# A change to a kernel

A Trainium2 kernel in raw Bass. Each change is traced through the code before it is run; then its result is given, and at the end why.

## The inputs

From the reference program:

~~~python
kernel_name = 'mk_rec_standalone_d1_rec_r8_d56f49'
~~~

The reference program's inputs, by name, type and shape:

~~~text
r_feature_vals: float32 [1024, 39]
r_feature_ids: int32 [1024, 39]
L0_rec_emb: float32 [125000, 16]
L0_rec_bias_emb: float32 [125000, 1]
L0_rec_cin_W0: float32 [200, 1521]
L0_rec_cin_b0: float32 [200]
L0_rec_cin_W1: float32 [200, 3900]
L0_rec_cin_b1: float32 [200]
L0_rec_cin_W2: float32 [200, 3900]
L0_rec_cin_b2: float32 [200]
L0_rec_dnn_W0: float32 [400, 624]
L0_rec_dnn_b0: float32 [400]
L0_rec_dnn_W1: float32 [400, 400]
L0_rec_dnn_b1: float32 [400]
L0_rec_fc_W: float32 [1, 800]
L0_rec_fc_b: float32 [1]
~~~

## The kernel

This version passes the check below. Parts that the changes do not touch are left out, as marked.

~~~python
from contextlib import ExitStack
import concourse.bass as bass
from concourse import mybir
P = 128
BATCH = 1024
FIELDS = 39
DIM = 16
VOCAB = 125000
EMB_COLS = DIM + 1
OUTS = 200
HID = 100
DNN = 400
TILES = BATCH // P
CHUNKS = TILES * DIM
SHIFTS = FIELDS // 2 + 1
PAIRS = SHIFTS * FIELDS
K_LAYER = [PAIRS, HID * FIELDS, HID * FIELDS]
KT = [-(-(k + 1) // P) for k in K_LAYER]
COL0 = [2 * OUTS * sum(KT[:n]) for n in range(3)]
QUARTER = 32
H_QUARTER = HID // 4
Q_COLS = QUARTER * KT[1]
GROUP = 4
DENSE_K = [FIELDS * DIM, DNN]
ROWS = [[P] * k for k in KT] + [[min(P, k - t) for t in range(0, k, P)] for k in DENSE_K]
FIRST, SECOND = 3, 4
DKT = len(ROWS[FIRST]) + len(ROWS[SECOND])
# ... lines 28 to 33 left out
H_MAIN = 96
M_MAIN = 31
# ... lines 36 to 38 left out
BLOCK_M = 8
LAST_T = KT[1] - 1
SPARE = 24
L0_ROWS = 3 * FIELDS
# ... lines 43 to 46 left out
PRING, DRING, BANKS = 3, 4, 3
# ... lines 48 to 53 left out
def present(i):
    if not isinstance(i, int):
        return (0, 1, 2)
    return tuple(n for n in range(3) if 0 <= i + 1 - n <= LAST)
def step_order(i):
    return [g for g in ORDER if layer_of(*g) in present(i)]
def p_num(i, k):
    if not isinstance(i, int):
        return i * 6 + k
    first = {-1: 0, 0: 2, CHUNKS - 1: 6 * (CHUNKS - 1) - 2, CHUNKS: 6 * CHUNKS - 6}
    return first.get(i, 6 * i) + k
# ... lines 65 to 74 left out
def some(n):
    return not isinstance(n, int) or n > 0
def rec_kernel(nc, x_store, vals, ids, table, w0_ab, w0_ba, w1, w2, d0, d0_b, d1, d1_b, fc_w, fc_b, out):
    with ExitStack() as ctx:
        def sb(name, shape, dt):
            return ctx.enter_context(nc.sbuf_tensor(name, shape, dt))
        def sem(name):
            return ctx.enter_context(nc.semaphore(name))
# ... lines 83 to 85 left out
        prod_p = sb("prod_p", [P, PRING, GROUP * P], F32)
# ... lines 87 to 94 left out
        idi = sb("idi", [P, TILES * FIELDS], I32)
# ... lines 96 to 101 left out
        hrep_s = [sb("hrep_s1", [P, P], F32), sb("hrep_s2", [P, P], F32)]
# ... lines 103 to 109 left out
        odd = [None, sb("odd1", [P, 3, OUTS], F32), sb("odd2", [P, 3, OUTS], F32)]
        idf = prod_p[:, 0, 0:TILES * FIELDS]
        neg = prod_p[:, 1, 0:TILES * FIELDS]
        both = xrep[:].rearrange("p b t n -> p (b t n)")
        raw0 = [both[:, n * KT[0] * OUTS:(n + 1) * KT[0] * OUTS].rearrange("p (k o) -> p k o", o=OUTS)
# ... lines 115 to 117 left out
        at = COL0[1] + DKT * 2 * DNN
# ... lines 119 to 131 left out
        D_PIECES = [(0, 3, D0_AT), (3, NK, D0_AT + 3 * DNN), (NK, NK + 2, 0), (NK + 2, DKT, 3 * BLOCK_M * P)]
# ... lines 133 to 137 left out
        hrep = [ctx.enter_context(nc.psum_tensor(f"hrep{n + 1}", [P, 4, P], F32)) for n in range(2)]
        prod_d = [ctx.enter_context(nc.psum_tensor(f"prod_d{n}", [P, GROUP * P], F32)) for n in range(BANKS)]
        def dram(name, shape):
            return nc.dram_tensor(name, shape, F32, kind="Internal").ap()
        xs = dram("xs", (CHUNKS, M_ALL, P))
        xe = dram("xe", (CHUNKS, QUARTER, 6, P))
        lin_ab = dram("lin_ab", (KT[0] * P, OUTS))
        lin_ba = dram("lin_ba", (KT[0] * P, OUTS))
        lin = [None, dram("lin1", (HID * FIELDS, OUTS)), dram("lin2", (HID * FIELDS, OUTS))]
        dense_in = x_store.rearrange("a b -> (a b)").rearrange("(k r n) -> k r n", k=TILES, n=P)
        s_small = sem("small_loaded")
        s_fc = sem("fc_loaded")
        s_lin = [sem(f"weights_in_rows{n}") for n in range(3)]
        s_w = [sem(f"weights_loaded{n}") for n in range(3)]
        s_pad = sem("pads_set")
# ... lines 153 to 156 left out
        s_one = sem("ones_stored")
        s_ids = sem("ids_step")
# ... lines 159 to 164 left out
        s_xs = sem("inputs_stored")
        s_xe = sem("input_extras_stored")
        s_l0x = sem("layer0_inputs_loaded")
        s_xblk = [sem(f"input_block{n}_loaded") for n in range(4)]
        s_prod_p = sem("p_products")
        s_prod_d = sem("d_products")
# ... lines 171 to 173 left out
        s_lo_d = sem("d_low")
# ... lines 175 to 181 left out
        s_hrep = [sem("h1_spread"), sem("h2_spread")]
# ... lines 183 to 202 left out
        def weights(layer):
            return W[:, COL0[layer]:COL0[layer] + KT[layer] * 2 * OUTS].rearrange(
                "p (k two o) -> p k two o", two=2, o=OUTS)
        def raw_weights(layer, a, b):
            if layer == 0:
                return raw0[0][:, a:b, :]
            if a >= ODD:
                return odd[layer][:, a - ODD:b - ODD, :]
            return weights(layer)[:, a:b, 1, :].bitcast(F32)
        ODD = KT[1] - 3
# ... lines 213 to 272 stand in the diff
                for q in range(4):
                    for j, n in ((0, QUARTER), (1, M_ALL - QUARTER)):
                        sp.dma_start(
                            xs[bass.ds(tile * DIM, DIM), QUARTER * j:QUARTER * j + n,
                               QUARTER * q:QUARTER * (q + 1)].rearrange("d c b -> c d b"),
                            xt[QUARTER * q:QUARTER * q + n, :, j, :]).then_inc(s_xs, 16)
            def spread_inputs(tile):
                sp.wait_ge(s_xs, tile * 128 + 128)
                waited()
# ... lines 282 to 296 stand in the diff
                for j in range(3):
                    x = field_rows(c, 0, M_ALL)
                    sp.dma_start(l0x[FIELDS * j:FIELDS * (j + 1), 0, :],
                                 bass.AP(tensor=x.tensor, offset=x.offset, ap=[[P, FIELDS], [1, P]])).then_inc(
                                     s_l0x, 16)
                    x = field_rows(c, KT[0] * j, FIELDS)
                    sp.dma_start(l0x[FIELDS * j:FIELDS * (j + 1), 1:L0_SLOTS, :],
                                 bass.AP(tensor=x.tensor, offset=x.offset,
                                         ap=[[P, FIELDS], [P, KT[0]], [1, P]])).then_inc(s_l0x, 16)
            def load_block(c, buf, e):
                n = min(BLOCK_M, M_MAIN - BLOCK_M * e)
                t0 = BLOCK_M * e
                sp.dma_start(xrep[0:H_MAIN, buf, t0:t0 + n, :].rearrange("p t n -> p (t n)"),
                             field_rows(c, t0, n).partition_broadcast(H_MAIN)).then_inc(s_xblk[e], 16)
                if e < 3:
                    sp.dma_start(xrep[H_MAIN:P, buf, t0:t0 + BLOCK_M, :].rearrange("p t n -> p (t n)"),
                                 field_rows(c, M_MAIN, BLOCK_M).partition_broadcast(QUARTER)).then_inc(
                                     s_xblk[e], 16)
                else:
                    sp.dma_start(xrep[H_MAIN:P, buf, SPARE:SPARE + 6, :],
                                 xe[bass.ds(c, 1), :, :, :].squeeze(0)).then_inc(s_xblk[e], 16)
            def step(i, buf):
                if not isinstance(i, int) or i + 2 <= LAST:
                    sp.wait_ge(s_prod_p, p_num(i, 1) + 1)
                    waited()
                    load_layer0(i + 2)
                full = 2 in present(i)
                if full:
                    sp.wait_ge(s_prod_d, d_num(i, 7) + 1)
                    waited()
                load_block(i + 1, buf, 1)
                if full:
                    sp.wait_ge(s_prod_d, d_num(i, 9) + 1)
                    waited()
                load_block(i + 1, buf, 2)
                if full:
                    sp.wait_ge(s_prod_p, p_num(i, 5) + 1)
                    waited()
                load_block(i + 1, buf, 0)
                if full:
# ... lines 337 to 358 stand in the diff
            with sp.Fori(0, TILES - 1) as k:
                for j in range(DIM):
                    if j == 9:
                        store_inputs(k + 1)
                    if j == 10:
                        spread_inputs(k + 1)
                    if j == 12:
                        sp.wait_ge(s_xe, (k + 2) * (16 * XE_DMAS))
                        waited()
                    step(k * DIM + (j + 2), (j + 1) % 2)
            for i in range(2 + DIM * (TILES - 1), LAST):
                step(i, (i + 1) % 2)
            sp.dma_start(dense_bias[:, 0:DNN], d0_b.partition_broadcast(P)).then_inc(s_dbias, 16)
            sp.dma_start(dense_bias[:, DNN:2 * DNN], d1_b.partition_broadcast(P)).then_inc(s_dbias, 16)
            whole, rest = DENSE_K[0] // P, DENSE_K[0] % P
            def load_dense(tile):
                to = dx[tile].rearrange("p (t n) -> p t n", n=P)
                sp.dma_start(to[:, 0:whole, :],
                             dense_in[tile, 0:whole * P, :].rearrange("(t p) n -> p t n", p=P)).then_inc(s_dx[tile], 16)
                sp.dma_start(to[0:rest, whole, :], dense_in[tile, whole * P:DENSE_K[0], :]).then_inc(s_dx[tile], 16)
# ... lines 379 to 381 left out
            for a, b, at in D_PIECES[0:2]:
                sp.dma_start(dense_raw(a, b, at), d0[:, a:b, :]).then_inc(s_draw[0], 16)
            sp.wait_ge(s_prod_p, p_num(LAST, 5) + 1)
            sp.wait_ge(s_prod_d, d_num(LAST, 11) + 1)
            for a, b, at in D_PIECES[2:4]:
                sp.dma_start(dense_raw(a, b, at), d1[:, a - NK:b - NK, :]).then_inc(s_draw[1], 16)
            sp.wait_ge(s_prod_p, p_num(CHUNKS, 5) + 1)
# ... lines 389 to 395 left out
        def _(pool):
            def waited():
                pool.sem_inc(s_mark, 1)
            def copy_idx(tile, nth):
                nc.gpsimd.tensor_copy(idx[:], idi[:, bass.ds(tile * FIELDS, FIELDS)]).then_inc(s_idx, 1)
                pool.wait_ge(s_idx, nth)
                waited()
            def gather(m):
                nc.gpsimd.indirect_dma_start(
                    out=raw[:, m * EMB_COLS:(m + 1) * EMB_COLS], out_offset=None, in_=table,
                    in_offset=bass.IndirectOffsetOnAxis(ap=idx[:, m:m + 1], axis=0)).then_inc(s_gather, 16)
            def scale(tile, reuse):
# ... lines 408 to 412 left out
                rows = raw[:].rearrange("p (m d) -> p d m", d=EMB_COLS)
                v = val[:, bass.ds(tile * FIELDS, FIELDS)]
                more = M_ALL - FIELDS
                nc.gpsimd.tensor_tensor(xin[:, :, 0:FIELDS], rows[:, 0:DIM, :],
                                        v.unsqueeze(1).broadcast_to([P, DIM, FIELDS]), ALU.mult).then_inc(s_xin, 1)
                nc.gpsimd.tensor_tensor(xin[:, :, FIELDS:M_ALL], rows[:, 0:DIM, 0:more],
                                        v[:, 0:more].unsqueeze(1).broadcast_to([P, DIM, more]),
                                        ALU.mult).then_inc(s_xin, 1)
                nc.gpsimd.tensor_tensor(fbias[:, bass.ds(tile * FIELDS, FIELDS)], rows[:, DIM, :], v,
                                        ALU.mult).then_inc(s_xin, 1)
                pool.wait_ge(s_xin, 3 * tile + 3)
                waited()
            def product(i, par, k):
                n, layer, tiles = p_num(i, k), layer_of("P", k), tiles_of("P", k)
# ... lines 427 to 436 stand in the diff
                to = prod_p[:, p_slot(i, k), 0:count * P].rearrange("p (t n) -> p t n", n=P)
                if layer == 0:
                    one, many = l0x[:, 0, :], l0x[:, 1 + a:1 + a + count, :]
                else:
                    one, many = hrep_s[layer - 1][:], xrep[:, (par + layer - 1) % 2, a:a + count, :]
                nc.gpsimd.tensor_tensor(to, one.unsqueeze(1).broadcast_to([P, count, P]), many,
                                        ALU.mult).then_inc(s_prod_p, 1)
            def low(i, k):
                n, slot, cols = p_num(i, k), p_slot(i, k), len(tiles_of("P", k)) * P
                pool.wait_ge(s_hi_p, n + 1)
                nc.gpsimd.tensor_tensor(xlo_p[:, slot, 0:cols], prod_p[:, slot, 0:cols],
# ... lines 448 to 456 stand in the diff
                        product(i + 1, 1 - par, ahead)
                    low(i, k)
            FREE_AT = 7
            def gathers(j):
                for m in range(FIELDS):
                    if m * (DIM - 1) // FIELDS == (j - FREE_AT - 1) % DIM:
                        gather(m)
# ... lines 464 to 466 left out
                                    pattern=[[-1, P]], channel_multiplier=1).then_inc(s_ident, 1)
            pool.wait_ge(s_ids, 4)
            copy_idx(0, 1)
            for m in range(FIELDS):
                gather(m)
# ... lines 472 to 484 stand in the diff
                    if j == FREE_AT:
                        scale(k + 1, True)
                        copy_idx((k + 2) % TILES, k + 3)
                    step(k * DIM + (j + 2), j % 2, 0)
            for i in range(2 + DIM * (TILES - 1), CHUNKS):
                step(i, i % 2, p_groups(i + 1)[0] if i < LAST else None)
            product(CHUNKS, 0, p_groups(CHUNKS)[0])
            step(CHUNKS, 0, None)
            pool.wait_ge(s_lo_p, p_num(CHUNKS, 5) + 1)
            nc.gpsimd.memset(prod_p[:, 0:2, DNN:GROUP * P], 0.0).then_inc(s_dpad, 1)
            def dense_weights_low(n):
                a, b, at = D_PIECES[n]
                pool.wait_ge(s_dwhi, n + 1)
                nc.gpsimd.tensor_tensor(dense_w[:, a:b, 1, :], dense_raw(a, b, at),
# ... lines 499 to 509 left out
        def _(pe):
# ... lines 511 to 513 left out
            def multiply(i, kind, g):
                layer, tiles = layer_of(kind, g), tiles_of(kind, g)
                c = i + 1 - layer
                if kind == "P":
                    pe.wait_ge(s_lo_p, p_num(i, g) + 1)
# ... lines 519 to 522 left out
                first, last = (kind, g) in (("P", 0), ("D", 0), ("D", 6)), (kind, g) in (("P", 1), ("P", 3), ("D", 11))
                if first and some(c):
                    pe.wait_ge((s_hbuf[0], s_hbuf[1], s_dot[2])[layer], c)
                if first and isinstance(i, int) and c == 0:
                    pe.wait_ge(s_wlo, W_DONE[layer])
                for n, t in enumerate(tiles):
# ... lines 529 to 531 left out
                    if layer > 0 and t == LAST_T:
# ... lines 533 to 535 left out
                        mm = split_tile(acc[layer], hi, lo, w, start, end)
                mm.then_inc(done, 1)
            def turn(l, c, i):
                pe.wait_ge(s_hbuf[l], c + 1)
                if not isinstance(c, int) or c > 0:
                    pe.wait_ge(s_prod_d, d_num(i, 5 + 6 * l) + 1)
# ... lines 542 to 557 stand in the diff
            step(0)
            step(1)
            with pe.Fori(2, LAST - 1) as i:
                step(i)
            step(LAST - 1)
            step(LAST)
            step(CHUNKS)
            def dense_first(tile):
# ... lines 566 to 569 left out
                for t, rows in enumerate(ROWS[FIRST]):
                    hi, lo = dx_hi[s][0:rows, t * P:(t + 1) * P], dx_lo[s][0:rows, t * P:(t + 1) * P]
                    whi, wlo = dense_w[0:rows, t, 0, :], dense_w[0:rows, t, 1, :]
# ... lines 573 to 584 left out
            def dense_second(tile):
                bank, s = hrep[tile % 2][:].rearrange("p s n -> p (s n)"), tile % 2
# ... lines 587 to 589 left out
                for t, rows in enumerate(ROWS[SECOND]):
                    hi, lo = dh_hi[s][0:rows, t * P:(t + 1) * P], dh_lo[s][0:rows, t * P:(t + 1) * P]
                    whi, wlo = dense_w[0:rows, NK + t, 0, :], dense_w[0:rows, NK + t, 1, :]
# ... lines 593 to 602 left out
                if tile >= 2:
                    dense_second(tile - 2)
                if tile >= 1:
                    dense_turn(tile - 1)
            dense_turn(TILES - 1)
            dense_second(TILES - 2)
# ... lines 609 to 614 stand in the diff
                else:
                    act.wait_ge(s_w[layer], 16 * W_DMAS[layer])
                for a, b in PIECES[layer]:
                    nc.scalar.activation(weights(layer)[:, a:b, 0, :], raw_weights(layer, a, b),
                                         ACT.Copy).then_inc(s_whi, 1)
            def high(i, kind, g):
                cols = len(tiles_of(kind, g)) * P
                if kind == "P":
                    n, slot = p_num(i, g), p_slot(i, g)
                    act.wait_ge(s_prod_p, n + 1)
                    if some(n - (PRING - 1)):
                        act.wait_ge(s_mm_p, n - (PRING - 1))
                    nc.scalar.activation(xhi_p[:, slot, 0:cols], prod_p[:, slot, 0:cols], ACT.Copy).then_inc(s_hi_p, 1)
                else:
                    n, slot = d_num(i, g), d_slot(i, g)
                    act.wait_ge(s_prod_d, n + 1)
                    if some(n - (DRING - 1)):
                        act.wait_ge(s_mm_d, n - (DRING - 1))
                    nc.scalar.activation(xhi_d[:, slot, 0:cols], prod_d[d_bank(i, g)][:, 0:cols],
                                         ACT.Copy).then_inc(s_hi_d, 1)
            def low_copy(layer, c, i):
                if layer == 2:
                    act.wait_ge(s_mm_d, d_num(i, 11) + 1)
                else:
                    act.wait_ge(s_mm_p, p_num(i, 1 + 2 * layer) + 1)
                if some(c):
                    act.wait_ge(s_acc[layer], c)
                nc.scalar.activation(acc_lo[:, layer, :], acc[layer][:, OUTS:2 * OUTS],
                                     ACT.Copy).then_inc(s_acclo[layer], 1)
            def take(l, c):
                act.wait_ge(s_dot[l], c + 1)
                if some(c):
                    act.wait_ge(s_turn[l], c)
                nc.scalar.activation(hbuf[l][:, 0:H_MAIN], acc[l][:, 0:H_MAIN], ACT.Relu)
                nc.scalar.activation(hbuf[l][:, H_MAIN:P].rearrange("p (j i) -> p j i", i=4),
                                     acc[l][:, H_MAIN:HID].unsqueeze(1).broadcast_to([P, 8, 4]),
                                     ACT.Relu).then_inc(s_hbuf[l], 1)
            def spread(l, c, i):
                act.wait_ge(s_turn[l], c + 1)
# ... lines 654 to 674 stand in the diff
                        spread(1, i - 1, i - 1)
                    if (kind, g) == ("D", 4) and 0 in layers:
                        low_copy(0, i + 1, i)
                    if (kind, g) == ("P", 3) and layers == (0, 1):
                        take(0, i + 1)
                        spread(0, i + 1, i)
                    if (kind, g) == ("D", 6) and 0 in layers:
                        take(0, i + 1)
                    if (kind, g) == ("D", 8) and 1 in layers:
                        low_copy(1, i, i)
                    if (kind, g) == ("D", 9) and 0 in layers:
                        spread(0, i + 1, i)
                    if (kind, g) == ("D", 10) and 1 in layers:
                        take(1, i)
                    if (kind, g) == ("D", 8) and layers == (2,):
                        dense_weights_high(0)
                    if (kind, g) == ("P", 5) and layers == (2,):
                        dense_weights_high(1)
                if layers == (0,):
                    low_copy(0, i + 1, i)
                    take(0, i + 1)
                    spread(0, i + 1, i)
                if layers == (0, 1):
                    low_copy(1, i, i)
                    take(1, i)
            def dense_weights_high(n):
                a, b, at = D_PIECES[n]
                act.wait_ge(s_draw[n // 2], 32)
                act.wait_ge(s_mm_p, p_num(LAST, 3) + 1)
                nc.scalar.activation(dense_w[:, a:b, 0, :], dense_raw(a, b, at), ACT.Copy).then_inc(s_dwhi, 1)
            def dense_high(tile):
                act.wait_ge(s_dx[tile], 32)
# ... lines 707 to 715 stand in the diff
            with act.Fori(2, LAST - 1) as i:
                step(i)
            step(LAST - 1)
            step(LAST)
            step(CHUNKS)
            dense_high(0)
# ... lines 722 to 724 left out
            low_copy(2, LAST, CHUNKS)
            dense_high(2)
            act.wait_ge(s_dpad, 1)
            for tile in range(TILES):
# ... lines 729 to 731 left out
                nc.scalar.activation(dense_h[tile % 2][:, 0:DNN], acc[tile % 2][:, 0:DNN], ACT.Relu).then_inc(s_dh, 1)
                if tile + 3 < TILES:
                    dense_high(tile + 3)
                act.wait_ge(s_dt, tile + 1)
                if tile >= 2:
                    act.wait_ge(s_db, tile - 1)
# ... lines 738 to 743 stand in the diff
                nc.vector.memset(odd[layer][H_MAIN:P, 0, :], 0.0)
            for buf in range(2):
                nc.vector.memset(xrep[H_MAIN:P, buf, LAST_T, :], 1.0)
            assert 2 * KT[0] * OUTS <= LAST_T * P
            for l in range(2):
                nc.vector.memset(hrep[l][H_MAIN:P, 1, :], 1.0)
# ... lines 750 to 763 stand in the diff
                    dve.wait_ge(s_xs, tile * 128)
                nc.vector.transpose(xt[:].rearrange("p d j s -> p (d j) s"),
                                    xin[:].rearrange("p d (j s) -> p (d j) s", s=QUARTER)).then_inc(s_xt, 1)
            def split_weights(layer):
                for n, (a, b) in enumerate(PIECES[layer]):
                    done = W_DONE[layer] - len(PIECES[layer]) + n + 1
                    dve.wait_ge(s_whi, done)
                    src, hi, lo = raw_weights(layer, a, b), weights(layer)[:, a:b, 0, :], weights(layer)[:, a:b, 1, :]
                    if layer > 0 and a == ODD:
                        nc.vector.tensor_tensor(lo[64:P, 2, :], hi[64:P, 2, :].bitcast(F32),
                                                hi[64:P, 2, :].bitcast(F32), ALU.subtract)
                        nc.vector.tensor_tensor(lo[0:64, 2, :], src[0:64, 2, :], hi[0:64, 2, :].bitcast(F32),
                                                ALU.subtract)
                        src, hi, lo = src[:, 0:2, :], hi[:, 0:2, :], lo[:, 0:2, :]
                    nc.vector.tensor_tensor(lo, src, hi.bitcast(F32), ALU.subtract).then_inc(s_wlo, 1)
# ... lines 779 to 785 stand in the diff
                    dve.wait_ge(s_lo_d, n - (BANKS - 1))
                a, count = tiles[0], len(tiles)
                to = prod_d[d_bank(i, d)][:, 0:count * P].rearrange("p (t n) -> p t n", n=P)
                if d % 6 == 5:
                    h = hrep[layer - 1][:, 1:1 + count, :]
                else:
                    h = hrep[layer - 1][:, 3 - d % 6 // 2 if d % 6 < 4 else 0, :].unsqueeze(1).broadcast_to(
                        [P, count, P])
                nc.vector.tensor_tensor(to, h, xrep[:, (par + layer - 1) % 2, a:a + count, :],
                                        ALU.mult).then_inc(s_prod_d, 1)
            def low(i, d):
                n, slot, bank = d_num(i, d), d_slot(i, d), prod_d[d_bank(i, d)]
                count = len(tiles_of("D", d))
# ... lines 799 to 806 left out
            def evacuate(layer, c):
                dve.wait_ge(s_acclo[layer], c + 1)
                nc.vector.tensor_tensor(acc[layer][:, 0:OUTS], acc[layer][:, 0:OUTS], acc_lo[:, layer, :],
                                        ALU.add).then_inc(s_acc[layer], 1)
                o, f, n = ((HID, 0, HID), (HID, HID, HID), (0, 2 * HID, OUTS))[layer]
                dve.wait_ge(s_acc[layer], c + 1)
                nc.vector.scalar_tensor_tensor(
                    out=spent[:, 0:n], in0=acc[layer][:, o:o + n], scalar=0.0, in1=fcw[:, f:f + n],
                    op0=ALU.max, op1=ALU.mult,
                    accum_out=part[:, bass.ds(c + layer * CHUNKS, 1)]).then_inc(s_dot[layer], 1)
            def d_groups(i):
                return [g for kind, g in step_order(i) if kind == "D"]
            def step(i, par, ahead):
                layers, mine = present(i), d_groups(i)
                for at, d in enumerate(mine):
                    if at + 2 < len(mine):
                        product(i, par, mine[at + 2])
                    elif at + 2 - len(mine) < len(ahead):
                        product(i + 1, 1 - par, ahead[at + 2 - len(mine)])
                    low(i, d)
                    if d == 3 and 1 in layers and not (isinstance(i, int) and i < 2):
                        evacuate(2, i - 2)
                    if d == 5 and 0 in layers:
                        evacuate(0, i + 1)
                    if d == 9 and 1 in layers:
                        evacuate(1, i)
                if layers == (0, 1):
                    evacuate(1, i)
            dve.wait_ge(s_w[0], 16 * W_DMAS[0])
            nc.vector.tensor_tensor(raw0[0], raw0[0], raw0[1], ALU.add).then_inc(s_wsum, 1)
# ... lines 837 to 843 left out
            step(0, 0, [])
# ... lines 845 to 847 left out
            step(1, 1, [0, 1])
            with dve.Fori(0, TILES - 1) as k:
                for j in range(DIM):
                    if j == 8:
                        turn_inputs(k + 1, True)
                    step(k * DIM + (j + 2), j % 2, [0, 1])
            for i in range(2 + DIM * (TILES - 1), CHUNKS):
                step(i, i % 2, d_groups(i + 1)[0:2] if i < LAST else [])
# ... lines 856 to 861 left out
            def dense_first_sum(tile):
                bank = acc[tile % 2][:, 0:DNN]
                dve.wait_ge(s_da, tile + 1)
                nc.vector.tensor_tensor(bank, bank, dense_bias[:, 0:DNN], ALU.add).then_inc(s_dasum, 1)
# ... lines 866 to 869 left out
            def dense_dot(tile):
                bank = hrep[tile % 2][:].rearrange("p s n -> p (s n)")[:, 0:DNN]
                dve.wait_ge(s_db, tile + 1)
                nc.vector.tensor_tensor(bank, bank, dense_bias[:, DNN:2 * DNN], ALU.add).then_inc(s_dbsum, 1)
# ... lines 874 to 888 left out
            nc.vector.tensor_reduce(sums[:, 0:3 * TILES], part[:].rearrange("p (n d) -> p n d", d=DIM),
                                    AX_X, ALU.add).then_inc(s_fin, 1)
            nc.vector.tensor_reduce(sums[:, 3 * TILES:4 * TILES], fbias[:].rearrange("p (t m) -> p t m", m=FIELDS),
                                    AX_X, ALU.add).then_inc(s_fin, 1)
            dve.wait_ge(s_fin, 2)
            T = TILES
            nc.vector.tensor_tensor(total[:, 0:T], sums[:, 0:T], sums[:, T:2 * T], ALU.add).then_inc(s_fin, 1)
            nc.vector.tensor_tensor(total[:, T:2 * T], sums[:, 2 * T:3 * T], sums[:, 3 * T:4 * T],
                                    ALU.add).then_inc(s_fin, 1)
            dve.wait_ge(s_fin, 4)
            nc.vector.tensor_tensor(total[:, 2 * T:3 * T], total[:, 0:T], total[:, T:2 * T], ALU.add).then_inc(s_fin, 1)
            dve.wait_ge(s_fin, 5)
            dve.wait_ge(s_ddot, TILES)
            nc.vector.scalar_tensor_tensor(out=score[:], in0=total[:, 2 * T:3 * T], scalar=fcb[:, 0:1],
                                           in1=dense_part[:], op0=ALU.add, op1=ALU.add).then_inc(s_fin, 1)
def kernel(**inputs):
# ... lines 905 to 908 left out
    def rows_to_tiles(rows, tiles):
        full = np.zeros((tiles * P, rows.shape[1]), np.float32)
# ... lines 911 to 919 left out
    def quartered_rows(n):
        used = H_QUARTER * FIELDS
        full = np.zeros((4, Q_COLS, OUTS), np.float32)
        full[:, :used] = a[f"L0_rec_cin_W{n}"].T.reshape(4, used, OUTS)
        full[0, used] = a[f"L0_rec_cin_b{n}"]
# ... lines 925 to 931 left out
        "w0_ab": rows_to_tiles(ab, KT[0]),
        "w0_ba": rows_to_tiles(ba, KT[0]),
# ... lines 934 to 950 left out
~~~

## The check

Each version is built for the chip and then run in the instruction-level simulator with its race detector on. The run must end, and the outputs must be finite and agree with the reference within bounds. A version can fail by a data race, a semaphore race, a deadlock, NaN or inf, wrong values, a read of memory that it has not written, or a refusal by the build. The simulator fills memory that was never written with NaN and refuses most reads of bytes that still belong to an earlier tile.

## Change 1, to the kernel above

~~~diff
--- before.py
+++ after.py
@@ -213,60 +213,18 @@
         PIECES = [[(0, KT[0])]] + 2 * [[(0, 8), (8, 16), (16, ODD), (ODD, KT[1])]]
         W_DONE = [1, 5, 9]
         LIN_DMAS = [2, 8, 8]
-        W_DMAS = [7, 24, 24]
+        W_DMAS = [7, 17, 17]
         @block.sync
         def _(sp):
             def waited():
                 sp.sem_inc(s_mark_sp, 1)
             sp.dma_start(idi[:], ids.rearrange("(p t) m -> p (t m)", p=P)).then_inc(s_small, 16)
             sp.dma_start(val[:], vals.rearrange("(p t) m -> p (t m)", p=P)).then_inc(s_small, 16)
-            sp.dma_start(lin_ab.rearrange("(t p) o -> p t o", p=P), w0_ab).then_inc(s_lin[0], 16)
-            sp.dma_start(lin_ba.rearrange("(t p) o -> p t o", p=P), w0_ba).then_inc(s_lin[0], 16)
-            for layer, src in ((1, w1), (2, w2)):
-                used = H_QUARTER * FIELDS
-                full = used // QUARTER
-                for q in range(4):
-                    rows = lin[layer][used * q:used * (q + 1), :]
-                    sp.dma_start(rows[0:full * QUARTER, :].rearrange("(t s) o -> s t o", s=QUARTER),
-                                 src[QUARTER * q:QUARTER * (q + 1), 0:full, :]).then_inc(s_lin[layer], 16)
-                    sp.dma_start(rows[full * QUARTER:used, :],
-                                 src[QUARTER * q:QUARTER * q + used - full * QUARTER, full, :]).then_inc(
-                                     s_lin[layer], 16)
-            sp.wait_ge(s_pad, 1)
-            sp.dma_start(xe[:, QUARTER - 4:QUARTER, 4, :].rearrange("c r n -> c r n"),
-                         prod_p[:, 2, :].rearrange("p (r n) -> p r n", n=P)).then_inc(s_one, 16)
-            sp.wait_ge(s_lin[0], 16 * LIN_DMAS[0])
-            for to, src in zip(raw0, (lin_ab, lin_ba)):
-                for j in range(3):
-                    n = min(KT[0], SHIFTS - KT[0] * j)
-                    sp.dma_start(to[FIELDS * j:FIELDS * (j + 1), 0:n, :],
-                                 src[KT[0] * FIELDS * j:KT[0] * FIELDS * j + n * FIELDS, :].rearrange(
-                                     "(t a) o -> a t o", a=FIELDS)).then_inc(s_w[0], 16)
-            sp.dma_start(raw0[0][L0_ROWS:L0_ROWS + 1, 0, :], lin_ab[PAIRS:PAIRS + 1, :]).then_inc(s_w[0], 16)
             sp.dma_start(fcw[:], fc_w.partition_broadcast(P)).then_inc(s_fc, 16)
             sp.dma_start(fcb[:], fc_b.partition_broadcast(P)).then_inc(s_fc, 16)
-            def load_weights(layer, src):
-                sp.wait_ge(s_lin[layer], 16 * LIN_DMAS[layer])
-                to, rest = raw_weights(layer, 0, ODD), odd[layer]
-                rows = lin[layer].rearrange("(h m) o -> h m o", m=FIELDS)
-                s = s_w[layer]
-                sp.dma_start(to[0:H_MAIN, :, :], rows[0:H_MAIN, 0:ODD, :]).then_inc(s, 16)
-                sp.dma_start(rest[0:H_MAIN, 0:2, :], rows[0:H_MAIN, ODD:LAST_T, :]).then_inc(s, 16)
-                for e in range(3):
-                    sp.dma_start(to[H_MAIN:P, BLOCK_M * e:BLOCK_M * (e + 1), :],
-                                 rows[QUARTER * e:QUARTER * (e + 1), M_MAIN:FIELDS, :]).then_inc(s, 16)
-                for j in range(8):
-                    sp.dma_start(to[H_MAIN + 4 * j:H_MAIN + 4 * j + 4, SPARE:ODD, :],
-                                 rows[H_MAIN:HID, j:j + 8 * 3 + 1:8, :]).then_inc(s, 16)
-                for j in range(7):
-                    sp.dma_start(rest[H_MAIN + 4 * j:H_MAIN + 4 * j + 4, 0, :],
-                                 rows[H_MAIN:HID, j + 8 * 4, :]).then_inc(s, 16)
-                bias = H_QUARTER * FIELDS
-                sp.dma_start(rest[P - 4:P - 3, 0, :],
-                             src[bias % QUARTER:bias % QUARTER + 1, bias // QUARTER, :]).then_inc(s, 16)
-                sp.dma_start(rest[H_MAIN:P, 1, :], rows[64:H_MAIN, LAST_T, :]).then_inc(s, 16)
-                for half in range(2):
-                    sp.dma_start(rest[64 * half:64 * half + 64, 2, :], rows[0:64, LAST_T, :]).then_inc(s, 16)
+            sp.wait_ge(s_pad, 1)
+            sp.dma_start(xe[:, QUARTER - 4:QUARTER, 4, :],
+                         prod_p[:, 2, :].rearrange("p (r n) -> p r n", n=P)).then_inc(s_one, 16)
             def store_inputs(tile):
                 sp.wait_ge(s_xt, tile + 1)
                 waited()
@@ -282,15 +240,15 @@
                 to = xe[bass.ds(tile * DIM, DIM), :, :, :]
                 rows = xs[bass.ds(tile * DIM, DIM), :, :]
                 for i in range(4):
-                    for t in range(5):
-                        n = 8 if t < 4 else 7
-                        sp.dma_start(to[:, i:4 * (n - 1) + i + 1:4, t, :],
-                                     rows[:, 8 * t:8 * t + n, :]).then_inc(s_xe, 16)
+                    sp.dma_start(to[:, i:QUARTER:4, 0:4, :].rearrange("d j t n -> d j (t n)"),
+                                 rows[:, 0:QUARTER, :].rearrange("d (j t) n -> d j (t n)", t=4)).then_inc(s_xe, 16)
+                    sp.dma_start(to[:, i:QUARTER - 4:4, 4, :],
+                                 rows[:, QUARTER:FIELDS, :]).then_inc(s_xe, 16)
                 sp.dma_start(to[:, :, 5, :], rows[:, LAST_T, :].unsqueeze(1).broadcast_to(
                     [DIM, QUARTER, P])).then_inc(s_xe, 16)
                 sp.dma_start(dense_in[bass.ds(tile, 1), :, :].rearrange("k (d m) n -> (k d) m n", m=FIELDS),
                              rows[:, 0:FIELDS, :]).then_inc(s_xe, 16)
-            XE_DMAS = 22
+            XE_DMAS = 10
             def field_rows(c, at, count):
                 return xs[bass.ds(c, 1), at:at + count, :].rearrange("c m n -> (c m n)")
             def load_layer0(c):
@@ -337,22 +295,21 @@
                     sp.wait_ge(s_prod_d, d_num(i, 11) + 1)
                     waited()
                 load_block(i + 1, buf, 3)
-            load_weights(1, w1)
             store_inputs(0)
-            spread_inputs(0)
+            sp.wait_ge(s_xs, 128)
             load_layer0(0)
             sp.wait_ge(s_wlo, W_DONE[0])
-            for e in (1, 2, 0, 3):
-                if e == 3:
-                    sp.wait_ge(s_one, 16)
-                    sp.wait_ge(s_xe, 16 * XE_DMAS)
+            for e in (1, 2, 0):
                 load_block(0, 0, e)
+            spread_inputs(0)
             sp.wait_ge(s_prod_p, p_num(-1, 1) + 1)
             load_layer0(1)
+            sp.wait_ge(s_one, 16)
+            sp.wait_ge(s_xe, 16 * XE_DMAS)
+            load_block(0, 0, 3)
             for e in (1, 2, 0, 3):
                 sp.wait_ge(s_xblk[e], 32)
                 load_block(1, 1, e)
-            load_weights(2, w2)
             sp.wait_ge(s_prod_p, p_num(0, 1) + 1)
             load_layer0(2)
             step(1, 0)
@@ -427,10 +384,10 @@
                 if k == 0:
                     pool.wait_ge(s_l0x, (i + 2) * 96)
                 elif k == 2:
-                    pool.wait_ge(s_hrep[0], i + 1)
+                    pool.wait_ge(s_hrep[0], (i + 1) * 2 - 1)
                     pool.wait_ge(s_xblk[0], (i + 1) * 32)
                 elif k == 4:
-                    pool.wait_ge(s_hrep[1], i)
+                    pool.wait_ge(s_hrep[1], i * 2 - 1)
                 if some(n - 2):
                     pool.wait_ge(s_lo_p, n - 2)
                 a, count = tiles[0], len(tiles)
@@ -448,9 +405,11 @@
                                         xhi_p[:, slot, 0:cols].bitcast(F32), ALU.subtract).then_inc(s_lo_p, 1)
             def p_groups(i):
                 return [g for kind, g in step_order(i) if kind == "P"]
-            def step(i, par, ahead):
+            def step(i, par, ahead, rows=()):
                 mine = p_groups(i)
                 for at, k in enumerate(mine):
+                    for m in rows[at * len(rows) // len(mine):(at + 1) * len(rows) // len(mine)]:
+                        gather(m)
                     if at + 1 < len(mine):
                         product(i, par, mine[at + 1])
                     elif ahead is not None:
@@ -472,13 +431,12 @@
             pool.wait_ge(s_pad, 1)
             scale(0, False)
             copy_idx(1, 2)
-            for j in range(FREE_AT + 1, DIM):
-                gathers(j)
-            pool.wait_ge(s_one, 16)
             product(-1, 1, 0)
             step(-1, 1, 0)
-            step(0, 0, 0)
-            step(1, 1, 0)
+            pool.wait_ge(s_one, 16)
+            early = [m for m in range(FIELDS) if m * (DIM - 1) // FIELDS < DIM - 1 - FREE_AT]
+            step(0, 0, 0, early[0:12])
+            step(1, 1, 0, early[12:])
             with pool.Fori(0, TILES - 1) as k:
                 for j in range(DIM):
                     gathers(j)
@@ -542,16 +500,16 @@
                 pe.transpose(hrep[l][:, 0, :], hbuf[l][:], ident[:]).then_inc(s_turn[l], 1)
             def step(i):
                 layers = present(i)
-                if layers == (2,):
-                    turn(1, i - 1, i - 1)
                 for kind, g in step_order(i):
                     multiply(i, kind, g)
-                    if (kind, g) == ("D", 1) and not (isinstance(i, int) and i < 1):
-                        turn(1, i - 1, i - 1)
-                    if (kind, g) == ("D", 7) and 0 in layers:
+                    if (kind, g) == ("P", 3) and 2 in layers and 0 in layers:
                         turn(0, i + 1, i)
+                    if (kind, g) == ("D", 10) and 1 in layers:
+                        turn(1, i, i)
                 if layers == (0,) or layers == (0, 1):
                     turn(0, i + 1, i)
+                if layers == (0, 1):
+                    turn(1, i, i)
             pe.wait_ge(s_ident, 2)
             pe.wait_ge(s_pad, 1)
             step(-1)
@@ -609,6 +567,47 @@
             dense_second(TILES - 1)
         @block.scalar
         def _(act):
+            def rows_of_weights(layer, src):
+                used = H_QUARTER * FIELDS
+                full = used // QUARTER
+                for q in range(4):
+                    rows = lin[layer][used * q:used * (q + 1), :]
+                    act.dma_start(rows[0:full * QUARTER, :].rearrange("(t s) o -> s t o", s=QUARTER),
+                                  src[QUARTER * q:QUARTER * (q + 1), 0:full, :]).then_inc(s_lin[layer], 16)
+                    act.dma_start(rows[full * QUARTER:used, :],
+                                  src[QUARTER * q:QUARTER * q + used - full * QUARTER, full, :]).then_inc(
+                                      s_lin[layer], 16)
+            def load_layer0_weights():
+                act.wait_ge(s_lin[0], 16 * LIN_DMAS[0])
+                act.wait_ge(s_pad, 1)
+                for to, src in zip(raw0, (lin_ab, lin_ba)):
+                    for j in range(3):
+                        n = min(KT[0], SHIFTS - KT[0] * j)
+                        act.dma_start(to[FIELDS * j:FIELDS * (j + 1), 0:n, :],
+                                      src[KT[0] * FIELDS * j:KT[0] * FIELDS * j + n * FIELDS, :].rearrange(
+                                          "(t a) o -> a t o", a=FIELDS)).then_inc(s_w[0], 16)
+                act.dma_start(raw0[0][L0_ROWS:L0_ROWS + 1, 0, :], lin_ab[PAIRS:PAIRS + 1, :]).then_inc(s_w[0], 16)
+            def load_weights(layer, src):
+                act.wait_ge(s_lin[layer], 16 * LIN_DMAS[layer])
+                to, rest = raw_weights(layer, 0, ODD), odd[layer]
+                rows = lin[layer].rearrange("(h m) o -> h m o", m=FIELDS)
+                s = s_w[layer]
+                act.dma_start(to[0:H_MAIN, :, :], rows[0:H_MAIN, 0:ODD, :]).then_inc(s, 16)
+                act.dma_start(rest[0:H_MAIN, 0:2, :], rows[0:H_MAIN, ODD:LAST_T, :]).then_inc(s, 16)
+                for e in range(3):
+                    act.dma_start(to[H_MAIN:P, BLOCK_M * e:BLOCK_M * (e + 1), :],
+                                  rows[QUARTER * e:QUARTER * (e + 1), M_MAIN:FIELDS, :]).then_inc(s, 16)
+                for i in range(4):
+                    act.dma_start(to[H_MAIN + i:P:4, SPARE:ODD, :],
+                                  rows[H_MAIN + i, 0:QUARTER, :].rearrange("(j t) o -> j t o", t=4)).then_inc(s, 16)
+                    act.dma_start(rest[H_MAIN + i:P - 4:4, 0, :],
+                                  rows[H_MAIN + i, QUARTER:FIELDS, :]).then_inc(s, 16)
+                bias = H_QUARTER * FIELDS
+                act.dma_start(rest[P - 4:P - 3, 0, :],
+                              src[bias % QUARTER:bias % QUARTER + 1, bias // QUARTER, :]).then_inc(s, 16)
+                act.dma_start(rest[H_MAIN:P, 1, :], rows[64:H_MAIN, LAST_T, :]).then_inc(s, 16)
+                for half in range(2):
+                    act.dma_start(rest[64 * half:64 * half + 64, 2, :], rows[0:64, LAST_T, :]).then_inc(s, 16)
             def split_weights(layer):
                 if layer == 0:
                     act.wait_ge(s_wsum, 1)
@@ -654,21 +653,28 @@
                 if some(c):
                     act.wait_ge(s_prod_p, p_num(i, 3 + 2 * l) + 1)
                 h = hrep[l][:, 0, :]
+                nc.scalar.activation(hrep_s[l][0:H_MAIN, :], h[0:H_MAIN, :], ACT.Copy)
+                nc.scalar.activation(hrep_s[l][H_MAIN:P, :], h[0:QUARTER, :], ACT.Copy).then_inc(s_hrep[l], 1)
                 nc.scalar.activation(hrep[l][0:H_MAIN, 2:4, :],
                                      h[0:H_MAIN, :].unsqueeze(1).broadcast_to([H_MAIN, 2, P]), ACT.Copy)
                 nc.scalar.activation(hrep[l][H_MAIN:P, 3, :], h[QUARTER:2 * QUARTER, :], ACT.Copy)
-                nc.scalar.activation(hrep_s[l][0:H_MAIN, :], h[0:H_MAIN, :], ACT.Copy)
-                nc.scalar.activation(hrep_s[l][H_MAIN:P, :], h[0:QUARTER, :], ACT.Copy)
                 nc.scalar.activation(hrep[l][H_MAIN:P, 2, :], h[2 * QUARTER:3 * QUARTER, :], ACT.Copy)
                 nc.scalar.activation(hrep[l][0:P - 4, 1, :], h[0:P - 4, :], ACT.Copy).then_inc(s_hrep[l], 1)
             def step(i):
                 layers = present(i)
                 inner = not (isinstance(i, int) and i < 1)
+                p_groups = [g for kind, g in step_order(i) if kind == "P"]
                 if layers == (2,):
+                    spread(1, i - 1, i - 1)
+                    high(i, "P", p_groups[0])
                     low_copy(2, i - 2, i - 1)
-                    spread(1, i - 1, i - 1)
                 for kind, g in step_order(i):
-                    high(i, kind, g)
+                    if kind == "D":
+                        high(i, kind, g)
+                    elif g != p_groups[-1]:
+                        high(i, kind, g + 1)
+                    elif 1 in layers and 2 in present(i + 1) and present(i + 1) != (2,):
+                        high(i + 1, kind, 0 if 0 in present(i + 1) else 2)
                     if (kind, g) == ("D", 2) and 1 in layers and not (isinstance(i, int) and i < 2):
                         low_copy(2, i - 2, i - 1)
                     if (kind, g) == ("D", 3) and 1 in layers and inner:
@@ -707,9 +713,18 @@
                 if tile >= 3:
                     act.wait_ge(s_da, tile - 2)
                 nc.scalar.activation(dx_hi[tile % 3], dx[tile], ACT.Copy).then_inc(s_dxhi, 1)
+            act.dma_start(lin_ab.rearrange("(t p) o -> p t o", p=P), w0_ab).then_inc(s_lin[0], 16)
+            act.dma_start(lin_ba.rearrange("(t p) o -> p t o", p=P), w0_ba).then_inc(s_lin[0], 16)
+            rows_of_weights(1, w1)
+            load_layer0_weights()
+            load_weights(1, w1)
+            rows_of_weights(2, w2)
             split_weights(0)
+            load_weights(2, w2)
+            high(-1, "P", 0)
             step(-1)
             split_weights(1)
+            high(0, "P", 0)
             step(0)
             split_weights(2)
             step(1)
@@ -738,6 +753,14 @@
                 nc.scalar.activation(dh_hi[tile % 2], prod_d[tile % 2][:], ACT.Copy).then_inc(s_dhhi, 1)
         @block.vector
         def _(dve):
+            dve.wait_ge(s_small, 32)
+            nc.vector.tensor_copy(idf, idi[:]).then_inc(s_ids, 1)
+            dve.wait_ge(s_ids, 1)
+            nc.vector.tensor_scalar(neg, idf, 0.0, float(VOCAB), ALU.is_lt, ALU.mult).then_inc(s_ids, 1)
+            dve.wait_ge(s_ids, 2)
+            nc.vector.tensor_tensor(idf, idf, neg, ALU.add).then_inc(s_ids, 1)
+            dve.wait_ge(s_ids, 3)
+            nc.vector.tensor_scalar(idi[:], idf, 0.0, float(VOCAB - 1), ALU.max, ALU.min).then_inc(s_ids, 1)
             for n in range(2):
                 nc.vector.memset(raw0[n], 0.0)
             for layer in (1, 2):
@@ -750,14 +773,6 @@
             nc.vector.memset(l0x[H_MAIN:P, :, :], 1.0)
             nc.vector.memset(xin[:, :, M_ALL:XT_COLS], 0.0)
             nc.vector.memset(prod_p[:, 2, :], 1.0).then_inc(s_pad, 1)
-            dve.wait_ge(s_small, 32)
-            nc.vector.tensor_copy(idf, idi[:]).then_inc(s_ids, 1)
-            dve.wait_ge(s_ids, 1)
-            nc.vector.tensor_scalar(neg, idf, 0.0, float(VOCAB), ALU.is_lt, ALU.mult).then_inc(s_ids, 1)
-            dve.wait_ge(s_ids, 2)
-            nc.vector.tensor_tensor(idf, idf, neg, ALU.add).then_inc(s_ids, 1)
-            dve.wait_ge(s_ids, 3)
-            nc.vector.tensor_scalar(idi[:], idf, 0.0, float(VOCAB - 1), ALU.max, ALU.min).then_inc(s_ids, 1)
             def turn_inputs(tile, reuse):
                 dve.wait_ge(s_xin, tile * 3 + 3)
                 if reuse:
@@ -779,7 +794,7 @@
             def product(i, par, d):
                 n, layer, tiles = d_num(i, d), layer_of("D", d), tiles_of("D", d)
                 if d % 6 == 0:
-                    dve.wait_ge(s_hrep[layer - 1], i + 2 - layer)
+                    dve.wait_ge(s_hrep[layer - 1], (i + 2 - layer) * 2)
                 if d in (0, 2, 4):
                     dve.wait_ge(s_xblk[1 + d // 2], (i + 1) * 32)
                 if some(n - (BANKS - 1)):
~~~

### Trace

1. Hunks in order.
- SP start: weight staging and `load_weights` leave SP, `W_DMAS` becomes [7,17,17], and the ones store to `xe` follows `s_pad`.
- `spread_inputs`: new `xe` layout, `XE_DMAS = 10`.
- SP prologue reordered; new wait `s_xs >= 128`; block 3 is loaded later.
- Pool `product`: `s_hrep` targets become 2n-1.
- Pool `step` takes `rows`; the early gathers move into steps 0 and 1; the `s_one` wait moves after `step(-1)`.
- PE: `turn(0)` moves to ("P",3), `turn(1)` to ("D",10).
- ACT: takes the weight DMAs, with new strided destinations `to[H_MAIN + i:P:4]`.
- ACT `spread`: two increments of `s_hrep`; `high("P")` runs one group ahead.
- ACT prologue: DMA calls, `high(-1,"P",0)`, `high(0,"P",0)`.
- DVE: the ids block moves before the memsets; the `s_hrep` target is doubled.

2. Counts.
- `load_weights`: 1+1+3+4·2+1+1+2 = 17, matching `W_DMAS`.
- Layer 0: 2·3+1 = 7.
- `xe`: 8+1+1 = 10, matching `XE_DMAS`.
- `early`: m·15//39 < 8 gives m ≤ 20, 21 rows. The old j = 8..15 covered indices 0..7, also m ≤ 20.
- `s_hrep`: spread c raises the value to 2c+1 after `hrep_s` and to 2c+2 at its end. Pool k=2 reads chunk i and waits 2i+1. Pool k=4 reads chunk i-1 and waits 2i-1. DVE waits for the full even value. All three agree.

3. Do the layouts of the new weights and inputs match? `KT[1]` = ceil(3901/128) = 31, so ODD = 28 and LAST_T = 30.
- Weight partition 96+4j+i, tile 24+t, holds h = 96+i, m = 4j+t.
- `xe` row 4j+i, slot t, holds field 4j+t, and lands on partition 96+row, tile SPARE+t.
- Tile 28: weight partition 96+4j+i (j<7) holds m = 32+j, and `xe` row 4j+i slot 4 holds field 32+j.
- The slice 96+i:124:4 has 7 rows, as does 32:39.
- `hbuf` columns 96+4j+i hold h = 96+i.

The values pair correctly.

4. Is the partition-stepped DMA destination legal? The step of 4 partitions sits in dim 0. The Trainium skill, "DMA: Bandwidth & Descriptors", says the generator takes the partition from dim 0 and names later dims stepping partitions as the fault. It does not say whether a dim-0 step above one is refused for a DMA. This stays open as a build risk. ACT is a legal HWDGE issuer, and `raw_weights` is bitcast to F32, so no cast occurs.

5. Which waits left with the SP block? `sp.wait_ge(s_pad, 1)` stood before all weight loads. On ACT, `load_layer0_weights` waits `s_lin[0]` and then `s_pad` 1, before every load into `raw0` and `odd`. The DVE memsets of those buffers precede the `s_pad` increment, so that write-after-write is closed. SP still waits `s_wlo >= W_DONE[0]` before `load_block` overwrites the `raw0` bytes in `xrep`. `load_layer0(0)` is now behind `s_xs >= 128`, which is 8 DMAs × 16, all of tile 0.

6. `prod_p` in the prologue. The ones store reads slot 2, and Pool now waits `s_one` only after `step(-1, 1, 0)`. By then it has written products `p_num(-1,0)`=0, `p_num(-1,1)`=1 and the look-ahead `p_num(0,0)`=2. If the slot were n % 3, product 2 would overwrite slot 2. `p_slot` is left out, so it is not guessed.

An order exists anyway through another path:
- Product (0,0) waits `s_l0x >= 192`, which needs `load_layer0(1)`.
- SP issues that before `sp.wait_ge(s_one, 16)`, so nothing printed ties it to the completion of the ones store.
- The earlier DMA on the same queue is not ordered by issue.

So the first line of this paragraph is wrong: no such path exists. Steady numbering is 6i+k, so a static slot would be k % 3 inside the loops. That gives (0,0) slot 0 and (0,2) as the first use of slot 2. In the prologue, ring spacing must fit the wait `s_lo_p >= n-2`. With k % 3, product (0,0) with n=2 would reuse slot 0 of n=0 while waiting `some(0)`, which is false, so there would be no wait. That would be a race in the passing code. The passing code therefore cannot give (0,0) slot 0, nor slot 1, which holds n=1. With PRING = 3 only slot 2 remains, unless lines 427–436 add a wait; those lines stand in the diff and show none. Product (0,0) writes slot 2.

One gap remains in the numbering. Step 0 has groups 0..3 numbered 2..5 and step 1 starts at 6, which is consistent with slot n % 3. Layer 0 at step 0 is present, so the look-ahead `product(0, 0, 0)` is issued inside `step(-1, 1, 0)`, before `pool.wait_ge(s_one, 16)`.

7. Following the access.
- Writer: Pool `tensor_tensor` into `prod_p[:, 2, 0:count*P]`.
- Reader: the SP DMA from `prod_p[:, 2, :]`, whose completion is signalled only on `s_one`.
- Waiters on `s_one`: Pool after the write, and SP after `load_layer0(1)`.
- Pool's chain before the write: `s_ids`, the gathers, `s_pad`, `s_xin`, `s_l0x` 96 and 192, and `s_hi_p` inside `low(-1,0)`.
- `s_hi_p` comes from ACT, which waits on `s_lin`, `s_pad`, `s_wsum` and `s_prod_p`, none of which follows `s_one`.
- `s_l0x` comes from later SP DMAs. The same DMA page states that HWDGE completion is not FIFO per issuing engine. `load_layer0` also uses 39-row patterns, so it does not use all 16 engines.

No semaphore edge orders the read of the ones before the overwrite. This is a write-after-read on SBUF. In time the store is long finished, but the race detector judges ordering.

8. PE `turn(0, i+1, i)` after ("P",3) waits `s_prod_d >= d_num(i,5)+1`. That covers the readers of `hrep[0]`, and `s_hbuf[0]` covers its input. ACT issues `take(0)` after ("D",6). A cycle would arise if ("P",3) came before work that ACT needs earlier; `ORDER` is left out, so this cannot be traced. `turn(1, i, i)` waits `d_num(i,11)`, whose product DVE issues two groups ahead, at d=9. `take(1,i)` follows `evacuate(1,i)` at d=9. No cycle shows in the printed lines.

9. ACT `high` look-ahead.
- Step -1: (-1,0) is explicit and (-1,1) comes in the loop. At the last group the test `1 in layers` fails, so (0,0) comes from the explicit call.
- Step 0 ends with (1,0), since `present(1)` = (0,1,2).
- Step LAST does not look ahead, because `present(CHUNKS)` = (2,), and that branch issues its own first group.

Each group is issued once, in order. At i = LAST-1 the next step has layer 0 only if i+2 ≤ LAST; it does not, so group 2 is chosen. In the `Fori`, `present` of a register gives group 0, which is right for i+1 ≤ LAST-1.

10. Early gathers write `raw` after `scale(0)` has waited `s_xin`, and read `idx` after `copy_idx(1, 2)` has waited. Both are unchanged in order. The DVE ids block uses slots 0 and 1, which Pool overwrites only after `s_ids >= 4`.

11. Weighing. The open build risk from the stepped partition DMA would come first, but no rule shown refuses it. The unordered overwrite of `prod_p` slot 2 against the ones store occurs in the prologue on every run, before any steady-state deadlock could arise. It rests on `p_slot` being inferred as n % 3. The forecast is a data race.

Verdict before the run: it fails with a data race (chance of passing: 22 in 100).

### Result

The version passed the check. It also gave the right result on a Trainium2 chip.

## Why change 1 passed

A near version failed with a data race:

~~~text
PsumBankConflict: PSUM bank conflict (core 0): DVE READ(hrep2) and the earlier Activation WRITE(hrep2) both use PSUM bank 4, partitions 0-31, and nothing orders them: the earlier instruction is Activation instruction #114 and engine DVE is only synchronized with Activation instructions through #110.
Prior Instruction I-4839 : ACT Activation out=[dt.float32@hrep2_set+128:[[512, 124], [1, 128]]] in=[dt.float32@hrep2_set:[[512, 124], [1, 128]], 0, 1, 0] func=ActivationFunctionType.Copy  update:S[h2_spread]++1
[cut]
~~~

From that version to this one (the hunks that bear on the fault; 3 others are left out):

~~~diff
--- before.py
+++ after.py
@@ -651,13 +651,12 @@
             def spread(l, c, i):
                 act.wait_ge(s_turn[l], c + 1)
+                if some(c):
+                    act.wait_ge(s_prod_p, p_num(i, 3 + 2 * l) + 1)
                 h = hrep[l][:, 0, :]
+                nc.scalar.activation(hrep_s[l][0:H_MAIN, :], h[0:H_MAIN, :], ACT.Copy)
+                nc.scalar.activation(hrep_s[l][H_MAIN:P, :], h[0:QUARTER, :], ACT.Copy).then_inc(s_hrep[l], 1)
                 nc.scalar.activation(hrep[l][0:H_MAIN, 2:4, :],
                                      h[0:H_MAIN, :].unsqueeze(1).broadcast_to([H_MAIN, 2, P]), ACT.Copy)
-                nc.scalar.activation(hrep[l][H_MAIN:P, 3, :], h[QUARTER:2 * QUARTER, :],
-                                     ACT.Copy).then_inc(s_hrep[l], 1)
-                if some(c):
-                    act.wait_ge(s_prod_p, p_num(i, 3 + 2 * l) + 1)
-                nc.scalar.activation(hrep_s[l][0:H_MAIN, :], h[0:H_MAIN, :], ACT.Copy)
-                nc.scalar.activation(hrep_s[l][H_MAIN:P, :], h[0:QUARTER, :], ACT.Copy).then_inc(s_hrep[l], 1)
+                nc.scalar.activation(hrep[l][H_MAIN:P, 3, :], h[QUARTER:2 * QUARTER, :], ACT.Copy)
                 nc.scalar.activation(hrep[l][H_MAIN:P, 2, :], h[2 * QUARTER:3 * QUARTER, :], ACT.Copy)
                 nc.scalar.activation(hrep[l][0:P - 4, 1, :], h[0:P - 4, :], ACT.Copy).then_inc(s_hrep[l], 1)
@@ -797,7 +795,5 @@
                 n, layer, tiles = d_num(i, d), layer_of("D", d), tiles_of("D", d)
                 if d % 6 == 0:
-                    dve.wait_ge(s_hrep[layer - 1], (i + 2 - layer) * 3 - 2)
-                if d % 6 == 2:
-                    dve.wait_ge(s_hrep[layer - 1], (i + 2 - layer) * 3)
+                    dve.wait_ge(s_hrep[layer - 1], (i + 2 - layer) * 2)
                 if d in (0, 2, 4):
                     dve.wait_ge(s_xblk[1 + d // 2], (i + 1) * 32)
~~~

The closest call is `hrep[l]`, shaped `[P, 4, P]` in fp32: 2 KiB, one whole PSUM bank. The Trainium skill, "PSUM — Partial Sum Buffer", says two engines on one bank and quadrant collide even at disjoint columns. So DVE may read `hrep` only after ACT's last write in `spread`. `dve.wait_ge(s_hrep[layer - 1], (i + 2 - layer) * 2)` ensures this: the even count comes from the final copy, into `hrep[l][0:P - 4, 1, :]`. Pool is released at the odd count but reads only `hrep_s`, in SBUF.

The near version released DVE at `* 3 - 2`, the increment on the slot 3 copy. I-4839 writes `hrep2` at offset 128 on 124 partitions, which is that final copy (#114). Four copies earlier is #110, the slot 3 copy. The reader is likely the `d % 6 == 0` product. By the skill's rule this could harm a chip wherever the two accesses overlap in time (not run).

The ones store from `prod_p[:, 2, :]` is likely covered by `sp.wait_ge(s_xs, 128)`. The 32-row `store_inputs` DMAs follow it on the SP queue, over all 16 engines. "DMA: Bandwidth & Descriptors" states that a completed later descriptor on one queue of one engine means the earlier one has finished reading. How the detector orders this pair is not shown.

The trace in hindsight. Steps 6 and 7 went wrong. Step 6 withdrew its first line with "no such path exists", and step 7 concluded "No semaphore edge orders the read of the ones before the overwrite". The inference that slot 2 is written before Pool's `s_one` wait is sound. But only the 39-row `load_layer0` DMAs were tested. Step 5 had already quoted `s_xs >= 128`. The printed chain runs: ones store, `store_inputs(0)` with `n = QUARTER` = 32 rows (16 engines), `sp.wait_ge(s_xs, 128)`, `load_layer0(0)`, then Pool's `s_l0x` wait of 96 before its first product. Step 7 took the DMA page's warning on completion order and left out its guarantee on earlier reads within one ring, which is all a write-after-read needs. Step 11 took the overwrite as unordered and built its forecast of a data race on it; the run reported no race.

Step 2's counts are right, but it never asked why DVE needs the full even value: the shared bank. Step 4's open build risk did not occur; the stepped destination built and ran.

To carry over. When one increment is split so that a consumer starts early, check that a PSUM reader still waits for the last write by another engine to that bank and quadrant, not just to its columns. Before calling an overwrite of a DMA's source unordered, list every later DMA on that queue that the chain waits for, and count its engines.
